# A change to a kernel

A Trainium2 kernel in raw Bass. Each change is traced through the code before it is run; then its result is given, and at the end why.

## The inputs

From the reference program:

~~~python
kernel_name = 'mk_adaln_ffn_d2_seqx_r4_cb9d26'
~~~

The reference program's inputs, by name, type and shape:

~~~text
x: float32 [4, 512, 256]
cond_8: float32 [4, 8]
L0_cond_weight: float32 [8, 256, 256]
L0_cond_mask: float32 [256, 256]
L0_cond_bias: float32 [256]
L0_ffn_router_w: float32 [8, 256]
L0_ffn_expert_weights: float32 [8, 256, 256]
L1_cond_W_base: float32 [256, 256]
L1_cond_b_base: float32 [256]
L1_cond_As: float32 [8, 16, 256]
L1_cond_Bs: float32 [8, 256, 16]
L1_ffn_gate_w: float32 [256, 8]
L1_ffn_exp_gate: float32 [8, 256, 352]
L1_ffn_exp_up: float32 [8, 256, 352]
L1_ffn_exp_down: float32 [8, 352, 256]
L1_ffn_sh_gate: float32 [2, 256, 352]
L1_ffn_sh_up: float32 [2, 256, 352]
L1_ffn_sh_down: float32 [2, 352, 256]
~~~

## The kernel

This version passes the check below. Parts that the changes do not touch are left out, as marked.

~~~python
from contextlib import ExitStack
import concourse.bass as bass
from concourse import mybir
ALU = mybir.AluOpType
ACT = mybir.ActivationFunctionType
AX = mybir.AxisListType
F32 = mybir.dt.float32
F16 = mybir.dt.float16
I32 = mybir.dt.int32
P = 128
HI, LO = 0, 1
PASSES = ((HI, HI), (LO, HI), (HI, LO))
# ... lines 13 to 22 left out
def build_program(nc, cond_gt, cond_er, xT, x, wc, mask, bias0, router, w0, wbase, bias1, lora_a, lora_b,
                  gate, w1, out):
    _, KT, N = xT.shape
    D = KT * P
    B = cond_er.shape[1]
    GH, _, TQ = wc.shape[1:4]
    Q = P // TQ
    E = gate.shape[2]
    S = N // B
    NT = N // P
# ... lines 33 to 35 left out
    NEXP, WE = w1.shape[1:]
    FT = 3
    F = (WE - FT * D) // (2 * KT)
    FS = [min(P, F - P * f) for f in range(FT)]
    SHARED = NEXP - E
    FLAT = NEXP * WE
    NP = NT
# ... lines 43 to 51 stand in the diff
    ST = SF // P + 1
    SR = [P] * (ST - 1) + [REST]
    DOWN_PASSES = [((HI, HI), (LO, HI), (HI, LO))] * (ST - 1) + [((HI, HI), (HI, LO))]
    EARLY = 3 * ST
    DOWN = {ST + 1: 0, EARLY - 1: 1, EARLY + 1: 2}
    WARM = 8
    SCALED = {EARLY + 1: (0, 1), EARLY + 3: (2,), B * ST - 1: (3,)}
    ROW = 2 * D
    DUMMY = 2 * P
    ENTRIES = K_TOP * NT
    w1_flat = w1.rearrange("p e w -> p (e w)")
    token_store = nc.dram_tensor("token_store", (N, ROW), F16).ap()
    results = nc.dram_tensor("results", (DUMMY + K_TOP * N, D), F32).ap()
    with ExitStack() as ctx:
        def sb(name, shape, dt, where=ctx):
            return where.enter_context(nc.sbuf_tensor(name, shape, dt))
        def sem(name):
            return ctx.enter_context(nc.semaphore(name))
# ... lines 70 to 75 stand in the diff
        wls = sb("wls", [P, B, 2, KT, D], F16)
        rs = sb("rs", [P, 2, 2, KT, E], F16)
        rin = sb("rin", [P, 2, KT, E], F32)
        ycol = sb("ycol", [P, GH * B], F32)
        stack = sb("stack", [P, Q], F32)
        mix = sb("mix", [P, GH * B, Q], F32)
# ... lines 82 to 86 left out
        before = sb("before", [P, P], F16)
        ones16 = sb("ones16", [P, P], F16)
        lane16 = sb("lane16", [P, P], F16)
        tile16 = sb("tile16", [P, TILES], F16)
        order16 = sb("order16", [P, ENTRIES], F16)
        lane = sb("lane", [P, 1], F32)
        dummy = sb("spare", [P, TILES], F32)
        slot_hi = sb("slot_hi", [P, ENTRIES], F32)
        slot_lo = sb("slot_lo", [P, ENTRIES], F32)
        inv = sb("inv", [P, 2, TILES], F32)
        row_f = sb("row_f", [P, TILES], F32)
        aux_f = sb("aux_f", [P, TILES], F32)
# ... lines 99 to 105 stand in the diff
        ex = sb("ex", [P, NT, E], F32)
        oh1 = sb("oh1", [P, NT, E], F32)
        oh2 = sb("oh2", [P, NT, E], F32)
        coef = sb("coef", [P, NT, E], F32)
        sel16 = sb("sel16", [P, 2 * NT, E], F16)
# ... lines 111 to 122 stand in the diff
        l0 = ExitStack()
        w0s = sb("w0s", [P, 2, KT, E * D], F16, l0)
        first = ExitStack()
        mask_in = sb("mask_in", [P, KT * D], F32, first)
        wacc = sb("wacc", [P, B, KT * D], F32, first)
        first.close()
# ... lines 129 to 140 left out
        rT = sb("rT", [P, 2, 2, KT, P], F16)
        ract = sb("ract", [P, 2, 2, F], F16)
        aT = sb("aT", [P, 2, FT, 2, P], F16)
        yb = sb("yb", [P, 2, D], F32)
        yg0 = sb("yg0", [P, K_TOP, TPB, D], F32)
# ... lines 146 to 157 left out
        bank = [ctx.enter_context(nc.psum_tensor(f"bank{i}", [P, 512], F32)) for i in range(8)]
        bank16 = [b[:].bitcast(F16) for b in bank]
        names = (
# ... lines 161 to 189 left out
            "s_pclo",
# ... lines 191 to 202 left out
            "s_idx",
# ... lines 204 to 206 left out
            "s_taken",
            "s_rowid",
            "s_gu",
            "s_sil",
            "s_prod",
            "s_ahi",
# ... lines 213 to 218 stand in the diff
            "s_ru",
            "s_rsil",
            "s_rprod",
            "s_rhi",
            "s_rlo",
            "s_rc",
            "s_rcx",
            "s_rd",
# ... lines 227 to 233 left out
        sm = {n: sem(n) for n in names}
# ... lines 235 to 238 left out
        s_piece = [sem(f"s_piece{c}") for c in range(NP)]
        s_row = [sem(f"s_row{c}") for c in range(2)]
# ... lines 241 to 243 left out
        PARTS = [slice(0, TPB), slice(TPB, NT)]
        ALL = slice(0, NT)
        block = ctx.enter_context(nc.Block())
        def w_gu(hl, k, g, f):
            full = SF - REST
            o = k * 2 * SF + (g * full + f * P if f < ST - 1 else 2 * full)
            return w1s[:, hl, o:o + (P if f < ST - 1 else 2 * REST)]
        def w_dn(hl, f):
            o = KT * 2 * SF + f * D
            return w1s[:, hl, o:o + D]
        def chunk(c, hl):
            return xs[:, c * TPB:(c + 1) * TPB, hl].rearrange("p t k n -> p k t n")
        def side(i):
            return (i + i // EARLY) % 2
        def h_bank(i):
            return bank[(i + 4) % 6 if i < B * KT else 4 + i % 2]
        def turned():
            return bank[6][:, 0:2 * D].rearrange("p (t k n) -> p t k n", t=2, k=KT)
        def known(i):
# ... lines 263 to 268 stand in the diff
            for s in range(-2, 3):
                step(s, s % 2)
            pairs = (TILES - 3 - ahead) // 2
            with eng.Fori(0, pairs) as j:
                step(j * 2 + 3, 1)
                step(j * 2 + 4, 0)
            for s in range(3 + 2 * pairs, TILES + 1):
                step(s, s % 2)
        @block.sync
        def _(sp):
            sp.dma_start(ycol[:], cond_gt).then_inc(sm["s_y"], 16)
            for k in range(KT):
                for h in range(GH):
                    sp.dma_start(wc_in[:, h, k], wc[:, h, k]).then_inc(s_wc[h * KT + k], 16)
            sp.dma_start(mask_in[:], mask).then_inc(sm["s_mask"], 16)
            def load_x(c):
                sp.dma_start(x_in[c], xT[:, :, c * S:(c + 1) * S]).then_inc(s_xin[c], 16)
            def load_w0(j):
                sp.dma_start(w0_in[j], w0[:, :, j * PW:(j + 1) * PW]).then_inc(s_w0in[j], 16)
# ... lines 288 to 293 left out
            sp.wait_ge(sm["s_mixed"], B)
            sp.dma_start(x1[:, 0:TPB], x[:, 0:TPB]).then_inc(s_x1[0], 16)
            load_w0(2)
            load_w0(3)
            sp.dma_start(x1[:, TPB:NT], x[:, TPB:NT]).then_inc(s_x1[1], 16)
            sp.wait_ge(sm["s_h"], B * KT)
            sp.dma_start(la[:], lora_a).then_inc(sm["s_lw"], 16)
            sp.dma_start(lb[:], lora_b).then_inc(sm["s_lw"], 16)
            sp.dma_start(wb_in[:], wbase).then_inc(sm["s_lw"], 16)
            def keep(c):
                sp.wait_ge(sm["s_rows"], (c + 1) * TPB)
                sp.dma_start(token_store[c * S:(c + 1) * S, :].rearrange("(t p) w -> p t w", p=P),
                             xrow[:, c * TPB:(c + 1) * TPB]).then_inc(sm["s_tok"], 16)
            for i in range(NP):
                if i >= 2:
                    sp.wait_ge(sm["s_pclo"], i - 1)
                sp.dma_start(piece[:, i % 2], w1_flat[:, i * PIECE:(i + 1) * PIECE]).then_inc(s_piece[i], 16)
                if i in (8, 12):
# ... lines 312 to 317 stand in the diff
                for k in range(K_TOP):
                    at = DUMMY + k * N + c * S
                    sp.dma_start(yg[c][:, k], results[at:at + S, :].rearrange("(t p) d -> p t d", p=P)
                                 ).then_inc(s_yg[c], 16)
            for t in range(0, NT, 2):
                sp.wait_ge(sm["s_acc"], t + 2)
                sp.wait_ge(sm["s_cmb"], t + 2)
                sp.dma_start(out[:, t:t + 2], x1[:, t:t + 2]).then_inc(sm["s_out"], 16)
            sp.wait_ge(sm["s_out"], 16 * TWO)
        @block.gpsimd
        def _(pool):
            done = [0]
            def link(ins):
                done[0] += 1
                ins.then_inc(sm["s_pool"], 1)
                pool.wait_ge(sm["s_pool"], done[0])
            link(nc.gpsimd.memset(ident[:], 0.0))
            link(nc.gpsimd.affine_select(out=ident[:], in_=ident[:], compare_op=ALU.not_equal, fill=1.0, base=0,
                                         pattern=[[-1, P]], channel_multiplier=1))
            nc.gpsimd.iota(lane16[:], [[1, P]], base=0, channel_multiplier=0, allow_small_or_imprecise_dtypes=True)
            nc.gpsimd.iota(tile16[:], [[1, TILES]], base=0, channel_multiplier=0,
                           allow_small_or_imprecise_dtypes=True)
# ... lines 340 to 351 stand in the diff
            link(nc.gpsimd.memset(ones16[:], 1.0))
            nc.gpsimd.affine_select(out=ident16[:], in_=ones16[:], compare_op=ALU.is_equal, fill=0.0, base=0,
                                    pattern=[[-1, P]], channel_multiplier=1)
            nc.gpsimd.affine_select(out=before[:], in_=ones16[:], compare_op=ALU.is_gt, fill=0.0, base=0,
                                    pattern=[[1, P]], channel_multiplier=-1).then_inc(sm["s_const"], 1)
            for i in range(NP):
                pool.wait_ge(sm["s_pcsc"], i + 1)
                for n in range(SHARES):
                    part = slice(n * PIECE // SHARES, (n + 1) * PIECE // SHARES)
                    at = slice(i * PIECE + part.start, i * PIECE + part.stop)
                    ins = nc.gpsimd.tensor_tensor(w1s[:, LO, at], piece[:, i % 2, part], w1s[:, HI, at], ALU.subtract)
                ins.then_inc(sm["s_pclo"], 1)
            pool.wait_ge(sm["s_tok"], 16 * B)
            pool.wait_ge(sm["s_rowid"], 1)
            def fetch(i):
# ... lines 367 to 376 stand in the diff
                    fetch(s + 4)
                if known(s - 1):
                    put(s - 1)
            for t in range(NT):
                c, q = t // TPB, t % TPB
# ... lines 382 to 384 left out
                nc.gpsimd.tensor_tensor(x1[:, t], x1[:, t], yg[c][:, 0, q], ALU.add).then_inc(sm["s_add1"], 1)
        @block.scalar
        def _(act):
# ... lines 388 to 488 left out
            def step(s, par):
                i, q = s + 1, 1 - par
                if known(i):
                    act.wait_ge(sm["s_rg"], i + 1)
                    if again(i):
                        act.wait_ge(sm["s_rprod"], i - 1)
                    nc.scalar.activation(sil[:, q, 0:F], bank[2 * q][:, 0:F], ACT.Silu,
                                         scale=1.0 / (SH1 * SW)).then_inc(sm["s_rsil"], 1)
                    act.wait_ge(sm["s_rprod"], i + 1)
                    if again(i):
                        act.wait_ge(sm["s_rc"], i - 1)
                    nc.scalar.activation(ract[:, q, HI], prod[:, q, 0:F], ACT.Copy).then_inc(sm["s_rhi"], 1)
                i = s - 1
                if known(i):
                    act.wait_ge(sm["s_rd"], i + 1)
                    if again(i):
                        act.wait_ge(s_put[q], landed(i - 2, q))
                    nc.scalar.activation(yb[:, q], bank[6 + q][:, 0:D], ACT.Copy).then_inc(sm["s_ry"], 1)
            act.wait_ge(sm["s_prod"], EARLY)
            run_tiles(act, step, 1)
            act.wait_ge(sm["s_rprod"], TILES)
            for i in range(EARLY, B * ST):
                shared_act(i)
                for c in SCALED.get(i, ()):
                    act.wait_ge(s_yg[c], 16 * K_TOP)
# ... lines 514 to 518 left out
        def _(dve):
            done = [0]
            def link(ins):
                done[0] += 1
                ins.then_inc(sm["s_dve"], 1)
                dve.wait_ge(sm["s_dve"], done[0])
            def h_lo(layer, c):
                for o in range(KT):
                    i = layer * B * KT + c * KT + o
                    dve.wait_ge(sm["s_hhi"], i + 1)
                    nc.vector.scalar_tensor_tensor(hs[:, LO, o, c * S:(c + 1) * S], h_bank(i)[:],
                                                   b_sc[:, layer, o:o + 1], hs[:, HI, o, c * S:(c + 1) * S],
                                                   ALU.add, ALU.subtract).then_inc(sm["s_hlo"], 1)
# ... lines 532 to 535 left out
            def w0_lo(j):
                dve.wait_ge(sm["s_w0hi"], j + 1)
                cols = slice(j * PW, (j + 1) * PW)
                nc.vector.scalar_tensor_tensor(w0s[:, LO, :, cols], w0_in[j], SW, w0s[:, HI, :, cols],
                                               ALU.mult, ALU.subtract).then_inc(sm["s_w0lo"], 1)
# ... lines 541 to 554 left out
            nc.vector.scalar_tensor_tensor(rs[:, :, LO].rearrange("p a k e -> p a (k e)"),
                                           rin[:].rearrange("p a k e -> p a (k e)"), SW,
                                           rs[:, :, HI].rearrange("p a k e -> p a (k e)"),
                                           ALU.mult, ALU.subtract).then_inc(sm["s_rsp"], 1)
# ... lines 559 to 563 left out
            def per_expert(a):
                return a.unsqueeze(1).to_broadcast([P, NT, E])
# ... lines 566 to 573 left out
            def largest(tiles):
                top(lg[:, tiles], M1, oh1, tiles)
                nc.vector.tensor_tensor(ex[:, tiles], lg[:, tiles], each(M1, tiles),
                                        ALU.subtract).then_inc(sm["s_exq"], 1)
# ... lines 578 to 596 left out
            def take_logits(layer, part, tiles):
                dve.wait_ge(sm["s_log"], 5 if layer else 2 * part + 1)
                at = bank[6 + layer][:, tiles.start * E:tiles.stop * E].rearrange("p (t e) -> p t e", e=E)
                ins = nc.vector.tensor_copy(lg[:, tiles], at)
                ins.then_inc(sm["s_lg"], 1)
# ... lines 602 to 611 left out
            def tr_lo(m):
                dve.wait_ge(sm["s_trhi"], m + 1)
                nc.vector.scalar_tensor_tensor(xs[:, 2 * m:2 * m + 2, LO], turned(), SX, xs[:, 2 * m:2 * m + 2, HI],
                                               ALU.mult, ALU.subtract).then_inc(sm["s_trlo"], 1)
# ... lines 616 to 620 left out
            def wl_sum(b):
                dve.wait_ge(sm["s_lora"], b + 1)
                nc.vector.scalar_tensor_tensor(wl[:, b % 2], wb_in[:], SWC, bank[7][:], ALU.mult,
                                               ALU.add).then_inc(sm["s_wlf"], 1)
                if b + 1 < B:
                    lora_scaled(b + 1)
            def wl_lo(b):
                dve.wait_ge(sm["s_wlhi"], b + 1)
                nc.vector.tensor_tensor(flat(wls[:, b, LO]), wl[:, b % 2], flat(wls[:, b, HI]),
                                        ALU.subtract).then_inc(sm["s_wllo"], 1)
            dve.wait_ge(sm["s_lw"], 48)
            lora_scaled(0)
            for m in range(TWO):
# ... lines 634 to 637 left out
                for j in range(PAIRS):
                    n = 2 * (m * PAIRS + j)
                    for h in range(2):
                        e = 2 * j + h
                        for a in range(2):
# ... lines 643 to 647 left out
                            nc.vector.scalar_tensor_tensor(x1[:, t], bank[(n + a) % 4][:, h * D:(h + 1) * D],
                                                           coef[:, t, e:e + 1], x1[:, t], ALU.mult,
                                                           ALU.add).then_inc(sm["s_comb"], 1)
# ... lines 651 to 669 left out
            def shares1():
                dve.wait_ge(sm["s_exp"], 3)
                link(nc.vector.tensor_tensor(t1[:], oh1[:], oh2[:], ALU.add))
                link(nc.vector.tensor_tensor(t1[:], ex[:], t1[:], ALU.mult))
                link(nc.vector.tensor_reduce(S2, t1[:], AX.X, ALU.add))
                link(nc.vector.reciprocal(REC, S2))
                link(nc.vector.tensor_scalar(REC, REC, 1.0 / (SA * SW), None, ALU.mult))
                link(nc.vector.tensor_tensor(coef[:], t1[:], each(REC, ALL), ALU.mult))
                link(nc.vector.tensor_tensor(t1[:], oh1[:], coef[:], ALU.mult))
                link(nc.vector.tensor_reduce(W1, t1[:], AX.X, ALU.add))
                link(nc.vector.tensor_tensor(t1[:], oh2[:], coef[:], ALU.mult))
                nc.vector.tensor_reduce(W2, t1[:], AX.X, ALU.add).then_inc(sm["s_w1"], 1)
# ... lines 682 to 698 stand in the diff
                link(nc.vector.tensor_reduce(W2, t1[:], AX.X, ALU.add))
                link(nc.vector.tensor_copy(idx[:], st[:, 7:9]))
                link(nc.vector.tensor_scalar(idx[:], idx[:], 7, None, ALU.arith_shift_right))
                link(nc.vector.tensor_copy(slot_hi[:], idx[:].rearrange("p k t -> p (k t)")))
                nc.vector.scalar_tensor_tensor(slot_lo[:], slot_hi[:], -float(P),
                                               st[:, 7:9].rearrange("p k t -> p (k t)"),
                                               ALU.mult, ALU.add).then_inc(sm["s_slots"], 1)
                dve.wait_ge(sm["s_slots"], 1)
            def hot_lanes(k):
                dve.wait_ge(sm["s_pclo"], NP)
                for n in range(k * ENTRIES // TPB, (k + 1) * ENTRIES // TPB):
                    nc.vector.tensor_scalar(hot_lo[:, n], lane16[:], slot_lo[:, n:n + 1], None, ALU.is_equal)
            def hot_tiles(step):
                shape = [P, ENTRIES, TILES]
                if step == 0:
                    link(nc.vector.tensor_tensor(hot_hi[:, :, 1], tile16[:].unsqueeze(1).to_broadcast(shape),
                                                 slot_hi[:].unsqueeze(2).to_broadcast(shape), ALU.is_equal))
                if step == 1:
                    nc.vector.tensor_scalar(hot_hi[:, :, 0], hot_hi[:, :, 1], lane[:, 0:1], None, ALU.mult)
                if step == 2:
                    nc.vector.tensor_tensor(hot_hi[:, :, 1], hot_hi[:, :, 1],
                                            order16[:].unsqueeze(2).to_broadcast(shape),
                                            ALU.mult).then_inc(sm["s_hot"], 1)
            def slot_tokens():
                dve.wait_ge(sm["s_inv"], 1)
                nc.vector.tensor_copy(inv[:].rearrange("p a i -> p (a i)"), bank[7][:, 0:2 * TILES]
                                      ).then_inc(sm["s_taken"], 1)
                dve.wait_ge(sm["s_taken"], 1)
                link(nc.vector.scalar_tensor_tensor(row_f[:], inv[:, 1], float(P), inv[:, 0], ALU.mult, ALU.add))
                link(nc.vector.scalar_tensor_tensor(aux_f[:], inv[:, 1], 0.0, dummy[:], ALU.is_equal, ALU.mult))
                link(nc.vector.tensor_tensor(row_out[:], row_f[:], aux_f[:], ALU.add))
                link(nc.vector.tensor_scalar(aux_f[:], inv[:, 1], NT + 1.5, -float(N), ALU.is_gt, ALU.mult))
                link(nc.vector.scalar_tensor_tensor(row_f[:], row_f[:], -float(DUMMY), aux_f[:], ALU.add, ALU.add))
# ... lines 732 to 744 stand in the diff
                dve.wait_ge(sm["s_add1"], t + 1)
                nc.vector.scalar_tensor_tensor(x1[:, t], yg[c][:, 1, q], W2[:, t:t + 1], x1[:, t],
                                               ALU.mult, ALU.add).then_inc(sm["s_cmb"], 1)
            def shared_dve(i):
                c, f, p = i // ST, i % ST, side(i)
                M = SR[f]
                up = bank[2 * p + 1][0:M] if f < ST - 1 else bank[2 * p][0:M]
# ... lines 752 to 760 left out
                low = acts[:, c % 2, f, LO] if f < ST - 1 else acts[REST:2 * REST, c % 2, f, HI]
                nc.vector.tensor_tensor(low, prod[0:M, p], acts[0:M, c % 2, f, HI],
                                        ALU.subtract).then_inc(sm["s_alo"], 1)
            def accumulate(c, tiles=()):
                if c == B - 1:
                    dve.wait_ge(sm["s_cmb"], NT)
                for q in range(TPB):
# ... lines 768 to 771 left out
                    nc.vector.scalar_tensor_tensor(x1[:, t], bank[4 + q][:, 0:D], 1.0 / (SA * SW), x1[:, t],
                                                   ALU.mult, ALU.add).then_inc(sm["s_acc"], 1)
# ... lines 774 to 776 left out
            for i in range(EARLY):
                shared_dve(i)
                if i == 2:
# ... lines 780 to 782 left out
                    nc.vector.tensor_copy(sel16[:, NT:], t1[:]).then_inc(sm["s_sel"], 1)
# ... lines 784 to 795 left out
            def step(s, par):
                i, q = s - 1, 1 - par
                if known(i):
                    dve.wait_ge(sm["s_rc"], i + 1)
                    if again(i):
                        dve.wait_ge(sm["s_rd"], i - 1)
                    n = FT - 1
                    nc.vector.tensor_copy(aT[:, q, 0:n].rearrange("p f a n -> p (f a n)").bitcast(F32),
                                          bank[5][:, 0:n * P])
                    nc.vector.tensor_copy(aT[0:FS[n], q, n].rearrange("p a n -> p (a n)").bitcast(F32),
                                          bank[5][0:FS[n], n * P:FT * P]).then_inc(sm["s_rcx"], 1)
                i = s + 2
                if known(i):
                    dve.wait_ge(sm["s_ra"], i + 1)
                    if again(i):
                        dve.wait_ge(sm["s_ru"], i - 1)
                    nc.vector.tensor_copy(rT[:, par].rearrange("p a k n -> p (a k n)").bitcast(F32),
                                          bank[4][:, 0:D]).then_inc(sm["s_rx"], 1)
                i = s + 1
                if known(i):
                    dve.wait_ge(sm["s_ru"], i + 1)
                    dve.wait_ge(sm["s_rsil"], i + 1)
                    nc.vector.scalar_tensor_tensor(prod[:, q, 0:F], bank[2 * q + 1][:, 0:F], SA / (SH1 * SW),
                                                   sil[:, q, 0:F], ALU.mult, ALU.mult).then_inc(sm["s_rprod"], 1)
                    dve.wait_ge(sm["s_rhi"], i + 1)
                    nc.vector.tensor_tensor(ract[:, q, LO], prod[:, q, 0:F], ract[:, q, HI],
                                            ALU.subtract).then_inc(sm["s_rlo"], 1)
            dve.wait_ge(sm["s_ahi"], EARLY)
            run_tiles(dve, step, 2)
            shares1()
            t = 0
            for i in range(EARLY, B * ST):
# ... lines 828 to 835 left out
            for t in range(t, NT):
                combine(t)
            accumulate(B - 1)
        @block.tensor
        def _(pe):
            def group(out_ap, terms, s=None):
                for i, (l, r) in enumerate(terms):
                    mm = nc.tensor.matmul(out_ap, l, r, start=(i == 0), stop=(i == len(terms) - 1))
# ... lines 844 to 849 stand in the diff
            pe.wait_ge(sm["s_mix"], 1)
            for k in range(KT):
                for h in range(GH):
                    pe.wait_ge(s_wc[h * KT + k], 16)
                    for b in range(B):
                        for q in range(TQ):
                            mm = nc.tensor.matmul(bank[b][q * Q:(q + 1) * Q, k * D:(k + 1) * D], mix[:, h * B + b],
                                                  wc_in[:, h, k, q], start=(h == 0), stop=(h == GH - 1))
                        if h == GH - 1 and k == KT - 1:
                            mm.then_inc(sm["s_mixed"], 1)
            def project0(c):
                for o in range(KT):
# ... lines 862 to 864 left out
                    group(h_bank(i)[:], [(wacc[:, c, k * D + o * P:k * D + (o + 1) * P], x_in[c][:, k])
                                         for k in range(KT)], "s_h")
            def project1(c):
                for o in range(KT):
                    i = B * KT + c * KT + o
                    pe.wait_ge(sm["s_hlo"], i - 1)
                    group(h_bank(i)[:].rearrange("p (t n) -> p t n", n=P),
                          [(wls[:, c, a, k, o * P:(o + 1) * P], xs[:, c * TPB:(c + 1) * TPB, b, k])
                           for k in range(KT) for a, b in PASSES], "s_h")
            def logits(layer, c):
                pe.wait_ge(sm["s_hlo"], (layer * B + c + 1) * KT)
                for t in range(c * TPB, (c + 1) * TPB):
                    mm = group(bank[6 + layer][:, t * E:(t + 1) * E],
                               [(hs[:, a, k, t * P:(t + 1) * P], rs[:, layer, b, k, :])
                                for k in range(KT) for a, b in PASSES])
                if c % 2 == 1 or (layer == 0 and c == 0):
                    mm.then_inc(sm["s_log"], 1)
# ... lines 882 to 889 left out
            def lora(b):
# ... lines 891 to 893 left out
                for k in range(KT):
                    mm = nc.tensor.matmul(bank[7][:, k * D:(k + 1) * D], la[:, k * P:(k + 1) * P], lbw[:, b % 2],
                                          start=True, stop=True)
                mm.then_inc(sm["s_lora"], 1)
            def transposes(m):
# ... lines 899 to 904 left out
                for a in range(2):
                    for k in range(KT):
                        o = (a * KT + k) * P
                        mm = nc.tensor.transpose(bank[6][:, o:o + P], x1[:, 2 * m + a, k * P:(k + 1) * P], ident[:])
                mm.then_inc(sm["s_tr"], 1)
            def token_rows(c, tiles):
                for t in range(c * TPB + tiles[0], c * TPB + tiles[1] + 1):
                    if t >= c * TPB + 2:
                        pe.wait_ge(sm["s_rows"], t - 1)
                    for a in range(2):
                        for k in range(KT):
                            o = (a * KT + k) * P
                            mm = nc.tensor.transpose(bank16[4 + t % 2][:, o:o + P], hs[:, a, k, t * P:(t + 1) * P],
                                                     ident16[:])
                    mm.then_inc(sm["s_rt"], 1)
# ... lines 920 to 956 left out
            def down(c, parts=(range(ST),)):
                for part in parts:
                    pe.wait_ge(sm["s_alo"], c * ST + part[-1] + 1)
                    for q in range(TPB):
                        if part[0] == 0:
                            if c == 0:
                                pe.wait_ge(sm["s_rows"], NT)
# ... lines 964 to 968 left out
                        for f in part:
                            for n, (a, b) in enumerate(DOWN_PASSES[f]):
                                mm = nc.tensor.matmul(bank[4 + q][:, 0:D],
                                                      acts[:, c % 2, f, a, q * P:(q + 1) * P], w_dn(b, f),
                                                      start=(f == 0 and n == 0), stop=(f == ST - 1 and n == 1))
                        if part[-1] == ST - 1:
                            mm.then_inc(sm["s_dn"], 1)
            def gate_up(i, between=None):
                c, f, p = i // ST, i % ST, side(i)
                if i == 0:
                    pe.wait_ge(sm["s_pclo"], -(-SHARED * WE // PIECE))
                if i >= 2:
                    pe.wait_ge(sm["s_prod"], i - 1)
                else:
                    pe.wait_ge(sm["s_comb"], NT * E - 4 + 4 * i)
                for g in range(2 if f < ST - 1 else 1):
                    if g and between is not None:
                        transposes(between)
                    mm = group(bank[2 * p + g][0:P if f < ST - 1 else 2 * REST],
                               [(w_gu(a, k, g, f), hs[:, b, k, c * S:(c + 1) * S])
                                for k in range(KT) for a, b in PASSES])
                mm.then_inc(sm["s_gu"], 1)
            def ranks():
                pe.wait_ge(sm["s_sel"], 1)
                sel = sel16[:].rearrange("p t e -> p (t e)")
                nc.tensor.matmul(bank[6][:, 0:NT * E], before[:], sel[:, NT * E:], start=True, stop=False)
                for d in range(1, NT):
                    nc.tensor.matmul(bank[6][:, 0:NT * E], ones16[:], sel[:, (NT - d) * E:(2 * NT - d) * E],
                                     start=False, stop=(d == NT - 1))
                for t in range(NT, 2 * NT):
                    mm = nc.tensor.matmul(bank[6][:, NT * E:NT * E + E], ones16[:], sel[:, t * E:(t + 1) * E],
                                          start=(t == NT), stop=(t == 2 * NT - 1))
                mm.then_inc(sm["s_rank"], 1)
            def inverse():
                pe.wait_ge(sm["s_hot"], 1)
                pe.wait_ge(sm["s_acc"], TPB)
                for n in range(ENTRIES):
                    mm = nc.tensor.matmul(bank[7][:, 0:2 * TILES], hot_lo[:, n],
                                          hot_hi[:, n].rearrange("p a i -> p (a i)"),
                                          start=(n == 0), stop=(n == ENTRIES - 1))
                mm.then_inc(sm["s_inv"], 1)
            def experts(ap):
                return nc.values_load_multi_w_load_instructions(
                    ap, engines=(nc.tensor.engine,), min_val=SHARED * WE, max_val=(NEXP - 1) * WE,
                    skip_runtime_bounds_check_because="the table's entries are clamped where it is made")[1]
# ... lines 1014 to 1020 stand in the diff
                if i == 2:
                    logits(1, B - 1)
                if i == 3:
                    token_rows(B - 1, (0, 1))
                if i == 4:
                    token_rows(B - 1, (2, 3))
                    ranks()
                if i == 12:
# ... lines 1029 to 1035 stand in the diff
                    pe.wait_ge(s_row[par], landed(i, par))
                    if isinstance(i, int) and i == 1:
                        pe.wait_ge(sm["s_rx"], i)
                    for a in range(2):
                        for k in range(KT):
                            o = (a * KT + k) * P
                            mm = nc.tensor.transpose(bank16[4][:, o:o + P], rows[:, par, o:o + P], ident16[:])
                    mm.then_inc(sm["s_ra"], 1)
                i = s - 1
                if known(i):
# ... lines 1046 to 1054 stand in the diff
                    for f in range(FT):
                        for a in range(2):
                            o = (2 * f + a) * P
                            mm = nc.tensor.transpose(bank16[5][0:FS[f], o:o + P],
                                                     ract[:, par, a, f * P:f * P + FS[f]], ident16[:])
                    mm.then_inc(sm["s_rc"], 1)
# ... lines 1061 to 1080 stand in the diff
            for i in range(EARLY, B * ST):
                if i > EARLY:
                    if i == EARLY + 1:
                        pe.wait_ge(sm["s_rprod"], TILES)
                    gate_up(i)
                if i in DOWN:
                    pe.wait_ge(sm["s_ry"], TILES)
                    down(DOWN[i])
            down(B - 1, (range(ST - 2), range(ST - 2, ST)))
def kernel(x, cond_8, L0_cond_weight, L0_cond_mask, L0_cond_bias, L0_ffn_router_w, L0_ffn_expert_weights,
# ... lines 1091 to 1095 left out
    Bb, S, D = x.shape
    N, KT = Bb * S, D // P
    E, R, _ = L1_cond_As.shape
    F = L1_ffn_exp_gate.shape[2]
# ... lines 1100 to 1124 left out
    ins = {
# ... lines 1126 to 1150 left out
~~~

## The check

Each version is built for the chip and then run in the instruction-level simulator with its race detector on. The run must end, and the outputs must be finite and agree with the reference within bounds. A version can fail by a data race, a semaphore race, a deadlock, NaN or inf, wrong values, a read of memory that it has not written, or a refusal by the build. The simulator fills memory that was never written with NaN and refuses most reads of bytes that still belong to an earlier tile. The race detector takes semaphore waits and drains, with what follows from them, as order. Queue order serves between TensorE's matmuls and transposes, except in the row-tile case below; on another engine it does not order a compute instruction's write after an earlier compute instruction's read, whatever the distance. It also counts as data races, when nothing orders them, two engines on one PSUM bank and 32-partition quadrant, reads included; two matmuls from different row tiles of one tiling mode into one bank and quadrant; and two Pool instructions in which different Q7 cores both read or both write the same 16 partitions, the cores being counted from each operand's start partition. A wait on an engine's compute instruction covers its earlier compute instructions. Most reads of SBUF or PSUM bytes last written under another tensor's name are refused, padding included.

## Change 1, to the kernel above

~~~diff
--- before.py
+++ after.py
@@ -43,9 +43,14 @@
     PIECE = FLAT // NP
     SHARES = 8
     K_TOP = 2
-    TILES = (N * K_TOP + E * (P - 1)) // P
-    PAD = E // 2
-    LOOPS = (TILES - 5) // 2
+    HALF = P // 2
+    TILES = ((N * K_TOP + E * (HALF - 1)) // HALF + 1) // 2
+    FULL = (N * K_TOP // HALF - E) // 2
+    OWNERS = FULL + 2 * (TILES - FULL)
+    PAD = E
+    MIXED = TILES - FULL
+    CYCLE = TILES // (MIXED + 1)
+    TURNS = MIXED - 1
     TWO = NT // 2
     SF = SHARED * F
     REST = SF % P
@@ -70,6 +75,8 @@
         def flat(ap):
             return ap.rearrange("p a b -> p (a b)")
         xrow = sb("xrow", [P, NT, ROW], F16)
+        own_gu = xrow[:].rearrange("p t w -> p (t w)")[:, 0:2 * KT * 2 * F].rearrange("p (a w) -> p a w", a=2)
+        own_dn = xrow[:].rearrange("p t w -> p (t w)")[:, 2 * KT * 2 * F:2 * WE].rearrange("p (a w) -> p a w", a=2)
         hs = sb("hs", [P, 2, KT, N], F16)
         x1 = sb("x1", [P, NT, D], F32)
         w1s = sb("w1s", [P, 2, FLAT], F16)
@@ -99,7 +106,7 @@
         row_in = sb("row_in", [P, TILES], I32)
         row_out = sb("row_out", [P, TILES], I32)
         rank_e = sb("rank_e", [P, E], F32)
-        tile_no = sb("tile_no", [1, TILES, E], F32)
+        tile_no = sb("tile_no", [1, OWNERS, 2 * E], F32)
         t1 = sb("t1", [P, NT, E], F32)
         t2 = sb("t2", [P, NT, E], F32)
         lg = sb("lg", [P, NT, E], F32)
@@ -111,12 +118,16 @@
         st = sb("st", [P, 9, NT], F32)
         M1, K1, M2, SUM, S2, REC, BIAS, W1, W2 = (st[:, i, :] for i in range(9))
         cnt = sb("cnt", [P, E], I32)
-        scan = sb("scan", [P, 2, PAD + E], F32)
-        base = sb("base", [P, E], F32)
+        halves = sb("halves", [P, 2, E], I32)
+        scan = sb("scan", [P, 2, PAD + 2 * E], F32)
+        base = sb("base", [P, 2, E], F32)
+        room = sb("room", [P, E], F32)
+        jump = sb("jump", [P, E], F32)
         idx = sb("idx", [P, 2, NT], I32)
-        tef = sb("tef", [1, TILES], F32)
-        te = sb("te", [1, TILES], I32)
-        te4 = sb("te4", [1, LOOPS, 4], I32)
+        tef = sb("tef", [1, OWNERS], F32)
+        odd = sb("odd", [1, OWNERS], F32)
+        te = sb("te", [1, OWNERS], I32)
+        te7 = sb("te7", [1, TURNS, 2 * CYCLE - 1], I32)
         exp_warm = sb("exp_warm", [1, 1], F32)
         warm = sb("warm", [P, 512], F16)
         xs = xrow[:].rearrange("p t (a k n) -> p t a k n", a=2, k=KT)
@@ -213,6 +224,8 @@
             "s_alo",
             "s_dn",
             "s_acc",
+            "s_own_gu",
+            "s_own_dn",
             "s_ra",
             "s_rx",
             "s_rg",
@@ -263,6 +276,12 @@
             return not isinstance(i, int) or 0 <= i < TILES
         def again(i):
             return not isinstance(i, int) or i >= 2
+        def mixed(i):
+            return i % CYCLE == 0 and 0 < i < TILES
+        def slot_tile(i):
+            return FULL + i // CYCLE - 1 if mixed(i) else i - i // CYCLE
+        def owner(i):
+            return FULL + 2 * (i // CYCLE - 1) if mixed(i) else slot_tile(i)
         def landed(i, par):
             return i * 8 + (16 - 8 * par)
         def run_tiles(eng, step, ahead):
@@ -312,6 +331,20 @@
                     keep(i // 4 - 2)
             keep(2)
             keep(3)
+            sp.wait_ge(sm["s_idx"], 1)
+            sp.wait_ge(sm["s_tok"], 16 * B)
+            sp.wait_ge(sm["s_pclo"], NP)
+            for n in range(MIXED):
+                at = nc.values_load_multi_w_load_instructions(
+                    te[0:1, FULL + 2 * n + 1:FULL + 2 * n + 2], engines=(nc.sync.engine,), min_val=SHARED * WE,
+                    max_val=(NEXP - 1) * WE,
+                    skip_runtime_bounds_check_because="the table's entries are clamped where it is made")[1][0]
+                if n:
+                    sp.wait_ge(sm["s_ru"], CYCLE * n + 1)
+                sp.dma_start(own_gu, w1s[:, :, bass.ds(at, KT * 2 * F)]).then_inc(sm["s_own_gu"], 16)
+                if n:
+                    sp.wait_ge(sm["s_rd"], CYCLE * n + 1)
+                sp.dma_start(own_dn, w1s[:, :, bass.ds(at + KT * 2 * F, FT * D)]).then_inc(sm["s_own_dn"], 16)
             sp.wait_ge(s_put[0], 16 * ((TILES + 1) // 2))
             sp.wait_ge(s_put[1], 16 * (TILES // 2))
             for c in range(B):
@@ -340,12 +373,12 @@
             nc.gpsimd.iota(order16[:], [[1, ENTRIES]], base=2, channel_multiplier=0,
                            allow_small_or_imprecise_dtypes=True)
             nc.gpsimd.iota(lane[:], [[0, 1]], base=0, channel_multiplier=1, allow_small_or_imprecise_dtypes=True)
-            nc.gpsimd.iota(dummy[:, 0:TILES - 1], [[0, TILES // 2], [P, 2]], base=0, channel_multiplier=1,
-                           allow_small_or_imprecise_dtypes=True)
-            nc.gpsimd.iota(dummy[:, TILES - 1:TILES], [[0, 1]], base=(TILES - 1) % 2 * P, channel_multiplier=1,
+            nc.gpsimd.iota(dummy[:], [[0, TILES // 2], [P, 2]], base=0, channel_multiplier=1,
                            allow_small_or_imprecise_dtypes=True)
             nc.gpsimd.iota(rank_e[:], [[-1, E]], base=E, channel_multiplier=0, allow_small_or_imprecise_dtypes=True)
-            nc.gpsimd.iota(tile_no[:], [[1, TILES], [0, E]], base=0, channel_multiplier=0,
+            nc.gpsimd.iota(tile_no[:, 0:FULL], [[2, FULL], [0, 2 * E]], base=0, channel_multiplier=0,
+                           allow_small_or_imprecise_dtypes=True)
+            nc.gpsimd.iota(tile_no[:, FULL:], [[1, OWNERS - FULL], [0, 2 * E]], base=2 * FULL, channel_multiplier=0,
                            allow_small_or_imprecise_dtypes=True)
             nc.gpsimd.memset(scan[:], 0.0)
             nc.gpsimd.memset(sel16[:], 0.0)
@@ -367,10 +400,12 @@
                 if i >= 2:
                     pool.wait_ge(sm["s_ra"], i - 1)
                 pool.indirect_dma_start(rows[:, i % 2], None, token_store,
-                                        bass.IndirectOffsetOnAxis(row_in[:, i:i + 1], 0)).then_inc(s_row[i % 2], 16)
+                                        bass.IndirectOffsetOnAxis(row_in[:, slot_tile(i):slot_tile(i) + 1], 0)
+                                        ).then_inc(s_row[i % 2], 16)
             def put(i):
                 pool.wait_ge(sm["s_ry"], i + 1)
-                pool.indirect_dma_start(results, bass.IndirectOffsetOnAxis(row_out[:, i:i + 1], 0),
+                pool.indirect_dma_start(results,
+                                        bass.IndirectOffsetOnAxis(row_out[:, slot_tile(i):slot_tile(i) + 1], 0),
                                         yb[:, i % 2], None).then_inc(s_put[i % 2], 16)
             for s in range(-4, TILES + 1):
                 if known(s + 4):
@@ -682,17 +717,27 @@
                 dve.wait_ge(sm["s_w1"], 1)
             def groups():
                 dve.wait_ge(sm["s_rank"], 1)
-                link(nc.vector.tensor_scalar(cnt[:], bank[6][:, NT * E:NT * E + E], float(P - 1), None, ALU.add))
-                link(nc.vector.tensor_scalar(cnt[:], cnt[:], 7, None, ALU.arith_shift_right))
-                link(nc.vector.tensor_copy(scan[:, 0, PAD:], cnt[:]))
-                for i, d in enumerate((1, 2, 4)):
+                link(nc.vector.tensor_scalar(cnt[:], bank[6][:, NT * E:NT * E + E], float(HALF - 1), None, ALU.add))
+                link(nc.vector.tensor_scalar(cnt[:], cnt[:], 6, None, ALU.arith_shift_right))
+                link(nc.vector.tensor_scalar(halves[:, 0], cnt[:], 1, None, ALU.arith_shift_right))
+                link(nc.vector.tensor_scalar(halves[:, 0], halves[:, 0], 2, None, ALU.mult))
+                link(nc.vector.tensor_tensor(halves[:, 1], cnt[:], halves[:, 0], ALU.subtract))
+                link(nc.vector.tensor_copy(scan[:, 0, PAD:], halves[:].rearrange("p a e -> p (a e)")))
+                for i, d in enumerate((1, 2, 4, 8)):
                     a, b = scan[:, i % 2], scan[:, (i + 1) % 2]
-                    link(nc.vector.tensor_tensor(b[:, PAD:], a[:, PAD:], a[:, PAD - d:PAD - d + E], ALU.add))
-                upto = scan[:, 1, PAD:]
-                link(nc.vector.tensor_tensor(base[:], upto, cnt[:], ALU.subtract))
+                    link(nc.vector.tensor_tensor(b[:, PAD:], a[:, PAD:], a[:, PAD - d:PAD - d + 2 * E], ALU.add))
+                link(nc.vector.tensor_tensor(base[:].rearrange("p a e -> p (a e)"), scan[:, 0, PAD:],
+                                             halves[:].rearrange("p a e -> p (a e)"), ALU.subtract))
+                nc.vector.tensor_scalar(room[:], halves[:, 0], float(HALF), None, ALU.mult)
+                link(nc.vector.tensor_tensor(jump[:], base[:, 1], base[:, 0], ALU.subtract))
+                link(nc.vector.scalar_tensor_tensor(jump[:], jump[:], float(HALF), room[:], ALU.mult, ALU.subtract))
             def slots():
                 rank = bank[6][:, 0:NT * E].rearrange("p (t e) -> p t e", t=NT)
-                link(nc.vector.scalar_tensor_tensor(t2[:], per_expert(base[:]), float(P), rank, ALU.mult, ALU.add))
+                link(nc.vector.tensor_tensor(t1[:], rank, per_expert(room[:]), ALU.is_ge))
+                link(nc.vector.tensor_tensor(t1[:], t1[:], per_expert(jump[:]), ALU.mult))
+                link(nc.vector.scalar_tensor_tensor(t2[:], per_expert(base[:, 0]), float(HALF), rank, ALU.mult,
+                                                    ALU.add))
+                link(nc.vector.tensor_tensor(t2[:], t2[:], t1[:], ALU.add))
                 link(nc.vector.tensor_tensor(t1[:], oh1[:], t2[:], ALU.mult))
                 link(nc.vector.tensor_reduce(W1, t1[:], AX.X, ALU.add))
                 link(nc.vector.tensor_tensor(t1[:], oh2[:], t2[:], ALU.mult))
@@ -732,13 +777,16 @@
                 nc.vector.tensor_scalar(row_in[:], row_f[:], 0.0, None, ALU.max).then_inc(sm["s_rowid"], 1)
             def tile_experts():
                 link(nc.vector.tensor_tensor(tile_no[:], tile_no[:],
-                                             scan[0:1, 1, PAD:].unsqueeze(1).to_broadcast([1, TILES, E]), ALU.is_ge))
+                                             scan[0:1, 0, PAD:].unsqueeze(1).to_broadcast([1, OWNERS, 2 * E]),
+                                             ALU.is_ge))
                 link(nc.vector.tensor_reduce(tef[:], tile_no[:], AX.X, ALU.add))
-                link(nc.vector.tensor_scalar(tef[:], tef[:], float(E - 1), float(WE), ALU.min, ALU.mult))
+                link(nc.vector.tensor_scalar(odd[:], tef[:], E - 0.5, -float(E * WE), ALU.is_gt, ALU.mult))
+                link(nc.vector.tensor_scalar(tef[:], tef[:], float(2 * E - 1), float(WE), ALU.min, ALU.mult))
+                link(nc.vector.tensor_tensor(tef[:], tef[:], odd[:], ALU.add))
                 link(nc.vector.tensor_scalar(te[:], tef[:], float(SHARED * WE), None, ALU.add))
-                for n, first_tile in enumerate((2, 3, 5, 6)):
-                    tiles = te[:, first_tile:first_tile + 2 * LOOPS - 1:2]
-                    ins = nc.vector.tensor_copy(te4[:, :, n], tiles)
+                for n, i in enumerate((2, 3, 4, 5, 6, 7, 8)):
+                    by = 2 if mixed(i) else CYCLE - 1
+                    ins = nc.vector.tensor_copy(te7[:, :, n], te[:, owner(i):owner(i) + by * (TURNS - 1) + 1:by])
                 ins.then_inc(sm["s_idx"], 1)
             def combine(t):
                 c, q = t // TPB, t % TPB
@@ -844,6 +892,12 @@
                 if s is not None:
                     mm.then_inc(sm[s], 1)
                 return mm
+            def pair(outs, upper, lower, s):
+                for i in range(len(upper)):
+                    for out_ap, terms in zip(outs, (upper, lower)):
+                        l, r = terms[i]
+                        mm = nc.tensor.matmul(out_ap, l, r, start=(i == 0), stop=(i == len(terms) - 1))
+                mm.then_inc(sm[s], 1)
             pe.wait_ge(sm["s_warm"], 1)
             for _ in range(WARM):
                 nc.tensor.matmul(bank[0][:], warm[:, 0:P], warm[:], start=True, stop=True)
@@ -1014,7 +1068,7 @@
             for i in range(EARLY):
                 if i == EARLY - 1:
                     pe.wait_ge(sm["s_idx"], 1)
-                    places = experts(te[0:1, 0:5])
+                    places = experts(te[0:1, 0:4]) + experts(te[0:1, FULL:FULL + 1])
                 gate_up(i, TWO - 1 if i == 0 else None)
                 if i == 1:
                     layer1_input(B - 1)
@@ -1029,7 +1083,7 @@
                     inverse()
                 if i in DOWN:
                     down(DOWN[i])
-            def step(s, par, down_at, gate_at):
+            def step(s, par, down_at, gate_at, down_own=None, gate_own=None):
                 q = 1 - par
                 i = s + 2
                 if known(i):
@@ -1046,9 +1100,18 @@
                     pe.wait_ge(sm["s_rcx"], i + 1)
                     if again(i):
                         pe.wait_ge(sm["s_ry"], i - 1)
-                    group(bank[6 + q][:, 0:D],
-                          [(aT[0:FS[f], q, f, a], w1s[0:FS[f], b, bass.ds(down_at + (KT * 2 * F + f * D), D)])
-                           for f in range(FT) for a, b in PASSES], "s_rd")
+                    if down_own is None:
+                        group(bank[6 + q][:, 0:D],
+                              [(aT[0:FS[f], q, f, a], w1s[0:FS[f], b, bass.ds(down_at + (KT * 2 * F + f * D), D)])
+                               for f in range(FT) for a, b in PASSES], "s_rd")
+                    else:
+                        pe.wait_ge(sm["s_own_dn"], down_own)
+                        pair((bank[6 + q][0:HALF, 0:D], bank[6 + q][HALF:P, 0:D]),
+                             [(aT[0:FS[f], q, f, a, 0:HALF],
+                               w1s[0:FS[f], b, bass.ds(down_at + (KT * 2 * F + f * D), D)])
+                              for f in range(FT) for a, b in PASSES],
+                             [(aT[0:FS[f], q, f, a, HALF:P], own_dn[0:FS[f], b, f * D:(f + 1) * D])
+                              for f in range(FT) for a, b in PASSES], "s_rd")
                 i = s
                 if known(i):
                     pe.wait_ge(sm["s_rlo"], i + 1)
@@ -1061,20 +1124,36 @@
                 i = s + 2
                 if known(i):
                     pe.wait_ge(sm["s_rx"], i + 1)
+                    if gate_own is not None:
+                        pe.wait_ge(sm["s_own_gu"], gate_own)
                     for g, done in enumerate(("s_rg", "s_ru")):
-                        group(bank[2 * par + g][:, 0:F],
-                              [(rT[:, par, a, k], w1s[:, b, bass.ds(gate_at + (k * 2 + g) * F, F)])
-                               for k in range(KT) for a, b in PASSES], done)
+                        if gate_own is None:
+                            group(bank[2 * par + g][:, 0:F],
+                                  [(rT[:, par, a, k], w1s[:, b, bass.ds(gate_at + (k * 2 + g) * F, F)])
+                                   for k in range(KT) for a, b in PASSES], done)
+                        else:
+                            pair((bank[2 * par + g][0:HALF, 0:F], bank[2 * par + g][HALF:P, 0:F]),
+                                 [(rT[:, par, a, k, 0:HALF], w1s[:, b, bass.ds(gate_at + (k * 2 + g) * F, F)])
+                                  for k in range(KT) for a, b in PASSES],
+                                 [(rT[:, par, a, k, HALF:P], own_gu[:, b, (k * 2 + g) * F:(k * 2 + g + 1) * F])
+                                  for k in range(KT) for a, b in PASSES], done)
             pe.wait_ge(sm["s_acc"], TPB + 1)
             for s in range(-2, 3):
-                step(s, s % 2, places[s - 1] if s >= 1 else None, places[s + 2])
-            with pe.Fori(0, LOOPS) as j:
-                a, b, c, d = experts(te4[0:1, bass.ds(j, 1), :].rearrange("p a b -> p (a b)"))
-                step(j * 2 + 3, 1, a, c)
-                step(j * 2 + 4, 0, b, d)
-            places = experts(te[0:1, TILES - 3:TILES])
-            for s in range(3 + 2 * LOOPS, TILES + 1):
-                step(s, s % 2, places[s - 1 - (TILES - 3)], None)
+                step(s, s % 2, places[owner(s - 1)] if s >= 1 else None, places[-1 if mixed(s + 2) else owner(s + 2)],
+                     gate_own=16 if mixed(s + 2) else None)
+            with pe.Fori(0, TURNS) as j:
+                d0, d1, d2, d3, g1, g2, g3 = experts(te7[0:1, bass.ds(j, 1), :].rearrange("p a b -> p (a b)"))
+                step(j * CYCLE + 3, 1, d0, d3)
+                step(j * CYCLE + 4, 0, d1, g1)
+                step(j * CYCLE + 5, 1, d2, g2, down_own=j * 16 + 16)
+                step(j * CYCLE + 6, 0, d3, g3, gate_own=j * 16 + 32)
+            last = slice(owner(TILES - CYCLE - 2), FULL)
+            places = experts(te[0:1, last])
+            low = experts(te[0:1, OWNERS - 2:OWNERS - 1])
+            for s in range(3 + CYCLE * TURNS, TILES + 1):
+                step(s, s % 2, low[0] if mixed(s - 1) else places[owner(s - 1) - last.start],
+                     places[owner(s + 2) - last.start] if known(s + 2) else None,
+                     down_own=16 * MIXED if mixed(s - 1) else None)
                 if s == TILES - 2:
                     gate_up(EARLY)
             pe.wait_ge(sm["s_rcx"], TILES)
~~~

### Trace

1. The diff, hunk by hunk.
 - Constants: `HALF`, a new `TILES`, `FULL`, `OWNERS`, `PAD = E`, `MIXED`, `CYCLE`, `TURNS`; `LOOPS` goes.
 - `own_gu`, `own_dn`: views of `xrow`.
 - `tile_no`, `halves`, `scan`, `base`, `room`, `jump`, `tef`, `odd`, `te`, `te7`: new sizes or names.
 - Semaphores `s_own_gu`, `s_own_dn`; helpers `mixed`, `slot_tile`, `owner`.
 - SP: 8 register loads and 16 copies from `w1s` into `xrow`.
 - Pool: iotas for `dummy` and `tile_no`; fetch and put index by `slot_tile(i)`.
 - DVE: half-tile grouping in `groups`, `slots`, `tile_experts`; `te7` tables.
 - PE: `pair`, new `step` arguments, a loop of four steps per turn, a new tail. `if s == TILES - 2: gate_up(EARLY)` stays as context.

2. Sizes. `bank[6][:, 0:2 * D]` split as t=2, k=KT, n=128 fits KT=2, D=256. With B=4 and TPB=4, S=512, N=2048, NT=16. The old scan distances 1, 2, 4 give E=8. Old `TILES` = (4096+1016)//128 = 39. New: (4096+504)//64 = 71, (71+1)//2 = 36. `FULL` = (64-8)//2 = 28, `OWNERS` = 44, `MIXED` = 8, `CYCLE` = 4, `TURNS` = 7. The parity of `TILES` has changed from odd to even.

3. Scan and slots. Four passes take buffer 0→1→0→1→0, and the readers use `scan[:, 0, PAD:]`. The largest shift, 8, starts at column 0, which the memset cleared. Full pairs total at least 64-8=56 halves, so tiles 0..27 have one expert each. For rank ≥ room, slot = 64·base1 + rank - room, which is what `jump` adds. `room` has no link of its own, but the next linked instruction's wait covers it. The `slots` additions take at most one PSUM input each. `halves` times integer `2` is small and exact, if the builder encodes that immediate as a number; nothing printed settles that.

4. Expert tables. `te7` entry i=2: te[2+3j]; the down step at s=3+4j handles tile 2+4j, owner 2+3j. Entry 4: te[28+2j], matching mixed tile 4+4j. Entry 8: te[30+2j], last index 42. j=6 ends at s=30, gating tile 32. Tail s=31..36: `last` = slice(23, 28); downs use owners 23, 24, low=te[42], 25, 26, 27. All match.

5. Is `xrow` free when SP overwrites it? SP waits `s_tok` ≥ 64, the full count of four copies, and each copy waited `s_rows`. The name remains `xrow`. Source `w1s` is complete after `s_pclo` ≥ 16. For n≥1, `s_ru` ≥ 4n+1 means mixed tile 4n has finished reading `own_gu`; `s_rd` ≥ 4n+1 does the same for `own_dn`. PE waits 16, 32 … 128. Copy n+1 cannot start until PE has consumed copy n, so the counts cannot be met by another copy. Cycle test: gate of tile 4(n+1), at s=4n+2, needs SP past `s_rd` ≥ 4n-3, issued at s=4n-3. No deadlock.

6. `pair` legality: outputs start at partitions 0 and 64, 64 columns each, and all rows start at 0. The two groups lie in different quadrants, so by the Trainium skill's PSUM page one `start` does not clear the other's bits. The last matmul's increment covers both, as matmuls complete in order.

7. Do the dummy rows still separate neighbouring puts? `slot_tile(4)` = 28 and `slot_tile(5)` = 4 are both even, so both use dummy rows `lane + 0`. ACT waits only for put i-2, hence puts 4 and 5 can be in flight together. Before, adjacent tiles had opposite parity. An overlap needs empty slots on the same lane in both, which depends on the routing and on row-exact tracking. This is a possible race, left open.

8. ACT and DVE loops with 36 tiles. ahead=1: 16 pairs, s=3..34, tail 35..36. ahead=2: 15 pairs, s=3..32, tail 33..36. No index passes 35.

9. The shared `gate_up(EARLY)` inside the tail. Question: which banks does it write, and who still reads them? `side(i)` = (i + i//EARLY) % 2 and banks are 2p, 2p+1. Under the old 39 tiles the call came at s=37, after `pe.wait_ge(sm["s_rlo"], i + 1)` for tile 37. That released banks 2, 3, while tile 38 in banks 0, 1 was pending. The passing version therefore needs p=1, that is, an even `EARLY`; p=0 would have collided with tile 38. The i == EARLY + 1 wait `s_rprod` ≥ TILES, before the other side (banks 0, 1), agrees.

10. Now `TILES - 2` is 34. Tile 35 has parity 1; its gate and up were issued at s=33 with par=1, into banks 2 and 3. At s=34 PE's waits reach `s_rcx` ≥ 34, `s_ry` ≥ 32 and `s_rlo` ≥ 35, which is tile 34, in banks 0 and 1. The block for i=s+2=36 is skipped. `gate_up(EARLY)` itself waits only `s_prod` ≥ EARLY-1, a shared-expert count met before the tiles began, and then writes `bank[2]` and `bank[3]` with `start=True`.

11. Readers of those banks: ACT at its s=34 reads `bank[2 * q]` with q=1 for tile 35's Silu; DVE at its s=34 reads `bank[2 * q + 1]` and increments `s_rprod` to 36. PE has waited for neither: `s_rlo` = 35 comes from DVE's s=33, and `s_rcx` = 34 comes from the first part of DVE's s=34, before the tile-35 read. The wait `s_rprod` ≥ TILES comes only at i=EARLY+1, after the write. ACT's Silu is likewise ordered only behind that `s_rprod` wait. Even where the reads happen early, nothing orders the write after them. The PSUM page calls two engines on one bank and quadrant a collision that hardware does not arbitrate.

12. Weighing. The unordered PE write to banks 2 and 3 against tile 35's ACT and DVE reads exists on every schedule; the dummy-row overlap is only possible and has the same class. Overwritten gate values would be a consequence of the same race. The immediate in step 3 is a minor build or value risk. The forecast is a PSUM data race near the end of the tile loop, caused by `TILES` turning even while `side(EARLY)` stayed 1.

Verdict before the run: it fails with a data race (chance of passing: 6 in 100).

### Result

The version failed with a data race.

~~~text
PsumBankConflict: PSUM bank conflict (core 0): PE WRITE(bank2) and the earlier Activation READ(bank2) both use PSUM bank 2, partitions 0-31, and nothing orders them: the earlier instruction is Activation instruction #246 and engine PE is only synchronized with Activation instructions through #244.
Prior Instruction I-1123 : ACT Activation wait:S[s_rprod]>=R[Activation_tmp_1120] out=[dt.float32@sil_set+512:[[1024, 128], [1, 352]]] in=[dt.float32@bank2_set:[[512, 128], [1, 352]], 0, 0.00006103515625, 0] func=ActivationFunctionType.Silu  update:S[s_rsil]++1
Current Instruction I-5068 :  PE Matmult wait:S[s_prod]>=17 out=[dt.float32@bank2_set:[[512, 128], [1, 512]]] in=[dt.float16@hs_set+1536:[[8192, 128], [1, 512]], dt.float16@w1s_set:[[43520, 128], [1, 128]]] start_tensor_calc=True stop_tensor_calc=False tile_size=(128, 128) tile_position=(0, 0) 
~~~

## Trying a fix

Steps 9 to 11 found it: I-5068 is `gate_up(EARLY)`, its `s_prod` 17 is `EARLY - 1`, and I-1123 is tile 35's Silu on `bank2`. `side` must follow the parity of `TILES`; step 7's dummy rows, the same slip, must follow processing order.

~~~diff
--- before.py
+++ after.py
@@ -268,5 +268,5 @@
             return xs[:, c * TPB:(c + 1) * TPB, hl].rearrange("p t k n -> p k t n")
         def side(i):
-            return (i + i // EARLY) % 2
+            return (i + i // EARLY * TILES) % 2
         def h_bank(i):
             return bank[(i + 4) % 6 if i < B * KT else 4 + i % 2]
@@ -374,6 +374,7 @@
                            allow_small_or_imprecise_dtypes=True)
             nc.gpsimd.iota(lane[:], [[0, 1]], base=0, channel_multiplier=1, allow_small_or_imprecise_dtypes=True)
-            nc.gpsimd.iota(dummy[:], [[0, TILES // 2], [P, 2]], base=0, channel_multiplier=1,
-                           allow_small_or_imprecise_dtypes=True)
+            for i in range(TILES):
+                nc.gpsimd.iota(dummy[:, slot_tile(i):slot_tile(i) + 1], [[0, 1]], base=i % 2 * P,
+                               channel_multiplier=1, allow_small_or_imprecise_dtypes=True)
             nc.gpsimd.iota(rank_e[:], [[-1, E]], base=E, channel_multiplier=0, allow_small_or_imprecise_dtypes=True)
             nc.gpsimd.iota(tile_no[:, 0:FULL], [[2, FULL], [0, 2 * E]], base=0, channel_multiplier=0,
~~~

With 36 tiles `side(18)` is 0, so the early call writes banks 0 and 1, whose last readers, tile 34's, are covered by `s_rlo` 35. Item 19 takes banks 2 and 3 behind `s_rprod` 36. Puts 4 and 5 now use different dummy rows. The 36 iotas cover each column once. The remaining risk is a left-out line that fixes a side by hand, or a wrong value that the stop at I-5068 hid. Chance of passing: 80 in 100.

The patched version passed the check.

The run confirms that the write named in the message is now ordered; the patched version was not run on a chip. The `side` line cures the bank fault and adds no wait. The new `dummy` rows separate each pair of adjacent puts, at the price of 36 small iotas for one. The failing run never reported that overlap, so their need is unproven. That overlap is not quite the same slip as the bank fault: it comes from `slot_tile`, which takes the tiles out of storage order, and not from the parity of `TILES`. No other printed line had to change for the check to pass.

## Why change 1 failed

The deciding rule is in the check and the message: two engines on one PSUM bank and quadrant need an order. The PSUM page of the Trainium skill says that hardware does not arbitrate. Before the change the odd `TILES` protected these lines: the last `s_rlo` wait before the call freed exactly the side that `side(EARLY)` chose. A chip could raise the collision error or overwrite tile 35's gate values; not run.

The trace in hindsight. Steps 9 to 11 decided it. Steps 9 and 10 hold, and so does the finding of step 11. Its sentence that the Silu is ordered only behind the `s_rprod` wait is too strong: PE's wait for `s_rlo` 36 at s=35 already orders both reads of tile 35, but it too comes after the write. The message confirms the ACT read of bank 2; the matching DVE read of bank 3 follows from the printed lines but is not named. Step 9 inferred an even `EARLY` from the passing kernel, and the message's 17 confirms 18. Step 3's doubt about the integer immediate closes for build and simulator, since the patched version keeps that line. Step 7's dummy-row overlap was never reported; the patched version gives adjacent puts different rows, so its pass does not show whether the check would have flagged the old ones.

To carry over. When a change alters the parity of a tile count, recompute which PSUM banks are free at every work item placed by `TILES - k` whose bank choice does not depend on `TILES`, and match it to the last wait before it.
